# A change to a kernel

A Trainium2 kernel in Tile for eight cores. Each change is traced through the code before it is run; then its result is given, and at the end why.

## The inputs

From the reference program:

~~~python
kernel_name = 'mk_flamingo_gated_d1_seqx_r4_5eb448'
~~~

The reference program's inputs, by name, type and shape, before any split over the cores:

~~~text
x: bfloat16 [16, 128, 512]
ctx_2048: bfloat16 [16, 128, 512]
g_xattn: bfloat16 [1]
g_ffn: bfloat16 [1]
L0_xattn_Wq: bfloat16 [128, 128]
L0_xattn_bq: bfloat16 [128]
L0_xattn_Wk: bfloat16 [128, 128]
L0_xattn_bk: bfloat16 [128]
L0_xattn_Wv: bfloat16 [128, 128]
L0_xattn_bv: bfloat16 [128]
L0_xattn_Wo: bfloat16 [128, 128]
L0_xattn_bo: bfloat16 [128]
L0_ffn_W_up: bfloat16 [2048, 512]
L0_ffn_W_gate: bfloat16 [2048, 512]
L0_ffn_W_down: bfloat16 [512, 2048]
~~~

## The kernel

This version passes the check below.

~~~python
import numpy as np
import ml_dtypes
from concourse import bass, mybir
from concourse.kernels.custom_comms.operand import get_peer_info
from concourse.libnrt import ArmIdentity
F32 = mybir.dt.float32
BF16 = mybir.dt.bfloat16
I32 = mybir.dt.int32
ALU = mybir.AluOpType
ACTF = mybir.ActivationFunctionType
AX = mybir.AxisListType
CORES = ("core_a", "core_b", "hbm")
NB = 2
C = 128
T = 512
H = 8
HC = 16
EPS = 1e-5
QEPS = 1e-8
SAFE_SQ = (60.0 * 4.0) ** 2
def input_shard_spec():
    return {
        "x": (CORES, None, None),
        "ctx_2048": (CORES, None, None),
        "L0_ffn_W_up": (CORES, None),
        "L0_ffn_W_gate": (CORES, None),
        "L0_ffn_W_down": (None, CORES),
    }
def _constants():
    M = np.zeros((128, 2, 128), np.float32)
    for g in range(2):
        for j in range(4):
            for c in range(HC):
                o = 16 * (4 * g + j)
                M[o + c, g, 32 * j + c] = 1.0
                if c < 8:
                    M[o + c + 8, g, 32 * j + 16 + c] = -1.0
                else:
                    M[o + c - 8, g, 32 * j + 16 + c] = 1.0
    n = np.arange(128)
    SD = ((n[:, None] // 32 == n[None, :] // 32) & (n[:, None] % 16 == n[None, :] % 16)).astype(np.float32)
    ident = np.eye(128, dtype=np.float32)
    inv = (1.0 / 10000.0 ** (np.arange(0, HC, 2, dtype=np.float32) / HC)).astype(np.float32)
    f = np.arange(T, dtype=np.float32)[:, None] * inv[None, :]
    f = np.concatenate([f, f], axis=-1).astype(np.float32)
    CS = np.zeros((128, T), np.float32)
    for j in range(4):
        CS[32 * j : 32 * j + 16] = np.cos(f).T
        CS[32 * j + 16 : 32 * j + 32] = np.sin(f).T
    SUM = np.where(n[None, :] % 32 < 16, SD, 0.0)
    ROW = np.zeros((128, 2), np.float32)
    ROW[:, 0] = n % 32 < 16
    ROW[:, 1] = n % 32 == 16
    NS = (n[:, None] // 32 == np.arange(4)[None, :]).astype(np.float32)
    blk = np.concatenate([M.reshape(128, 256), CS, SD, ident, SUM, ROW, NS], axis=1)
    return blk.astype(ml_dtypes.bfloat16)
def kernel(tc, ins, outs):
    nc = tc.nc
    x, ctx = ins["x"], ins["ctx_2048"]
    out = outs[0]
    cblk = _constants()
    NCB = cblk.shape[1]
    cdram = nc.inline_tensor(cblk, name="kconst")
    from contextlib import ExitStack
    ET = mybir.EngineType
    with ExitStack() as es:
        es.enter_context(tc.manual_schedule(engines={ET.PE, ET.DVE, ET.Activation, ET.Pool}))
        sb = es.enter_context(tc.sbuf_pool(name="sb", bufs=1))
        pp = es.enter_context(tc.sbuf_pool(name="pp", bufs=2))
        ppp = es.enter_context(tc.sbuf_pool(name="ppp", bufs=6))
        ps_s = es.enter_context(tc.psum_pool(name="ps_s", bufs=2))
        ps_v = es.enter_context(tc.psum_pool(name="ps_v", bufs=1))
        ps_f = es.enter_context(tc.psum_pool(name="ps_f", bufs=3))
        def S(shape, dt, name, pool=None):
            return (pool or sb).tile(shape, dt, name=name)
        def F(shape=(128, 512), dt=F32):
            return ps_f.tile(list(shape), dt, name="f")
        def PVt(shape=(128, 512), dt=F32):
            return ps_v.tile(list(shape), dt, name="pv")
        wz = S([128, 512], BF16, "wz")
        nc.vector.memset(wz[:], 0.0)
        mhalf = S([128, 1], F32, "mhalf")
        nc.gpsimd.memset(mhalf[:], -0.5)
        groups = [list(range(8))]
        wall = [S([128, 8, 1024], BF16, f"wall{i}") for i in range(3)]
        allpart = S([1, 8, 3], F32, "allpart")
        allnm = S([128, 8, 2], F32, "allnm")
        wcm = tc.collective(
            replica_groups=groups, shared_outs=[w[:] for w in wall] + [allpart[:], allnm[:]], sems=5
        )
        xt = [S([128, T], BF16, f"x{b}") for b in range(NB)]
        ct = [S([128, T], BF16, f"c{b}") for b in range(NB)]
        kc = S([128, 1024], BF16, "kc")
        kc3 = S([128, NCB - 1024], BF16, "kc3")
        wsm = {k: S([128, 128], BF16, k) for k in ("Wk", "Wq", "Wv", "Wo")}
        wu_n = S([128, 2, T], BF16, "wu_n")
        wg_n = S([128, 2, T], BF16, "wg_n")
        wd_n = S([128, 4, 256], BF16, "wd_n")
        bias = {k: S([128, 1], BF16, k) for k in ("bk", "bq", "bv", "bo")}
        def load(dst, src, q=nc.sync):
            q.dma_start(out=dst, in_=src)
        wu_d = ins["L0_ffn_W_up"].rearrange("(a p) d -> p a d", p=128)
        load(kc[:, 0:256], cdram[:, 0:256], nc.scalar)
        load(ct[0][:], ctx[0], nc.scalar)
        load(bias["bk"][:], ins["L0_xattn_bk"][:].unsqueeze(1), nc.gpsimd)
        load(bias["bq"][:], ins["L0_xattn_bq"][:].unsqueeze(1), nc.gpsimd)
        load(xt[0][:], x[0])
        load(wsm["Wk"][:], ins["L0_xattn_Wk"][:, :])
        load(wsm["Wq"][:], ins["L0_xattn_Wq"][:, :])
        load(kc[:, 256:1024], cdram[:, 256:1024])
        load(wu_n[:, 0, :], wu_d[:, 0, :])
        load(wu_n[:, 1, :], wu_d[:, 1, :])
        load(xt[1][:], x[1])
        load(wsm["Wv"][:], ins["L0_xattn_Wv"][:, :])
        load(wg_n[:], ins["L0_ffn_W_gate"].rearrange("(a p) d -> p a d", p=128))
        load(wd_n[:], ins["L0_ffn_W_down"].rearrange("(a p) e -> p a e", p=128))
        load(wsm["Wo"][:], ins["L0_xattn_Wo"][:, :])
        load(ct[1][:], ctx[1])
        load(kc3[:], cdram[:, 1024:NCB])
        V = [S([128, 4, H, 32], BF16, f"V{b}") for b in range(NB)]
        for b in range(NB):
            nc.gpsimd.memset(V[b][:, :, :, 16:32], 0.0)
            nc.gpsimd.memset(V[b][:, :, :, 16:17], 1.0)
        ones = S([128, 128], F32, "ones")
        nc.gpsimd.memset(ones[:], 1.0)
        onesb = S([128, 1], BF16, "onesb")
        nc.gpsimd.memset(onesb[:], 1.0)
        cM = kc[:, 0:256]
        cCS = kc[:, 256:768]
        cSD = kc[:, 768:896]
        cI = kc[:, 896:1024]
        cSUM = kc3[:, 0:128]
        cROW = kc3[:, 128:130]
        cNS = kc3[:, 130:134]
        pw = PVt()
        def warm(n, cols=512):
            for _ in range(n):
                nc.tensor.matmul(pw[:, 0:cols], lhsT=wz[:, 0:128], rhs=wz[:, 0:cols])
        class LN:
            def __init__(self, src, dst):
                self.src, self.dst = src, dst
            def stats(self):
                st = S([128, 6], F32, "st", pp)
                self.mv = S([128, 2], F32, "mv", pp)
                ve = S([128, 1], F32, "ve", pp)
                self.rs = S([128, 1], F32, "rs", pp)
                nc.vector.bn_stats(out=st[:], in_=self.src)
                nc.vector.bn_aggr(out=self.mv[:], in_=st[:])
                nc.vector.tensor_scalar(ve[:], self.mv[:, 1:2], EPS, None, ALU.add)
                nc.gpsimd.tensor_tensor(self.rs[:], ve[:], mhalf[:], ALU.pow)
            def apply(self):
                nc.vector.tensor_scalar(self.dst, self.src, self.mv[:, 0:1], self.rs[:], ALU.subtract, ALU.mult)
        xn = [S([128, T], BF16, f"xn{b}") for b in range(NB)]
        Q = [S([128, 2, T], BF16, f"Q{b}") for b in range(NB)]
        K = [S([128, 2, T], BF16, f"K{b}") for b in range(NB)]
        wvT = S([128, 128], BF16, "wvT")
        woT = S([128, 128], BF16, "woT")
        wkT = S([128, 256], BF16, "wkT")
        wqT = S([128, 256], BF16, "wqT")
        bqk = S([128, 4], F32, "bqk")
        st_ = {}
        def prep(w, r):
            p = F()
            nc.tensor.matmul(p[:, 0:256], lhsT=wsm[w][:], rhs=cM)
            nc.scalar.activation(r[:], p[:, 0:256], ACTF.Copy)
        def biases():
            pb = F()
            for i, k in enumerate(("bq", "bk")):
                for g in range(2):
                    nc.tensor.matmul(pb[:, 2 * i + g : 2 * i + g + 1], lhsT=cM[:, 128 * g : 128 * g + 128], rhs=bias[k][:])
            return pb
        def transpose_w(w, dst):
            p = F((128, 128), BF16)
            nc.tensor.transpose(p[:], wsm[w][:], cI)
            nc.vector.tensor_copy(dst[:], p[:])
        def transpose_pe(w):
            p = st_["t"] = F((128, 128), BF16)
            nc.tensor.transpose(p[:], wsm[w][:], cI)
        def transpose_copy(dst):
            nc.vector.tensor_copy(dst[:], st_.pop("t")[:])
        def k_proj(b, g):
            p = st_["k", b, g] = F()
            nc.tensor.matmul(p[:], lhsT=wkT[:, 128 * g : 128 * g + 128], rhs=ct[b][:])
        def k_rope(b, g):
            kr = st_["kr", b, g] = S([128, T], BF16, "kr", pp)
            nc.vector.scalar_tensor_tensor(kr[:], st_.pop(("k", b, g))[:], bqk[:, 2 + g : 3 + g], cCS, ALU.add, ALU.mult)
        def k_sum(b, g):
            p = st_["s", b, g] = F()
            nc.tensor.matmul(p[:], lhsT=cSD, rhs=st_.pop(("kr", b, g))[:])
        def k_copy(b, g, act=False):
            p = st_.pop(("s", b, g))
            if act:
                nc.scalar.activation(K[b][:, g, :], p[:], ACTF.Copy)
            else:
                nc.vector.tensor_copy(K[b][:, g, :], p[:])
        def k_rope_half(h):
            p = st_["k", 0, 0]
            if h == 0:
                st_["kr", 0, 0] = S([128, T], BF16, "kr", pp)
            c = slice(256 * h, 256 * h + 256)
            nc.vector.scalar_tensor_tensor(st_["kr", 0, 0][:, c], p[:, c], bqk[:, 2:3], cCS[:, c], ALU.add, ALU.mult)
        def k_sum_half(h):
            c = slice(256 * h, 256 * h + 256)
            p = st_["s", h] = F()
            nc.tensor.matmul(p[:, 0:256], lhsT=cSD, rhs=st_["kr", 0, 0][:, c])
        def k_copy_half(h, act):
            p = st_.pop(("s", h))
            c = slice(256 * h, 256 * h + 256)
            if act:
                nc.scalar.activation(K[0][:, 0, c], p[:, 0:256], ACTF.Copy)
            else:
                nc.vector.tensor_copy(K[0][:, 0, c], p[:, 0:256])
        def q_proj(b, g):
            p = st_["q", b, g] = take()
            nc.tensor.matmul(p[:], lhsT=wqT[:, 128 * g : 128 * g + 128], rhs=xn[b][:])
        def q_rope(b, g):
            nc.vector.scalar_tensor_tensor(
                Q[b][:, g, :], st_.pop(("q", b, g))[:], bqk[:, g : g + 1], cCS, ALU.add, ALU.mult
            )
        def idle(n):
            st_["d"] = F()
            nc.tensor.matmul(st_["d"][:, 0:n], lhsT=wz[:, 0:128], rhs=wz[:, 0:n])
        def take():
            return st_.pop("d") if "d" in st_ else F()
        def v_proj(b):
            p = st_["v", b] = take()
            for sc in range(4):
                nc.tensor.matmul(p[:, 128 * sc : 128 * sc + 128], lhsT=ct[b][:, 128 * sc : 128 * sc + 128], rhs=wvT[:])
        def v_copy(b):
            nc.vector.tensor_copy(V[b][:, :, :, 0:16], st_.pop(("v", b))[:].rearrange("p (s h c) -> p s h c", s=4, h=H))
        att = [S([128, 4, H, HC], BF16, f"att{b}") for b in range(NB)]
        def unit(u):
            b, r = divmod(u, 16)
            g, r = divmod(r, 8)
            return (b, g) + divmod(r, 4)
        def score_mm(u, dsts):
            b, g, pr, sc = unit(u)
            for jj in range(2):
                j = 2 * pr + jj
                nc.tensor.matmul(
                    dsts[jj],
                    lhsT=K[b][32 * j : 32 * j + 32, g, 128 * sc : 128 * sc + 128],
                    rhs=Q[b][32 * j : 32 * j + 32, g, :],
                )
        def scores(u):
            s = st_["sc", u] = ps_s.tile([128, 2, 512], F32, name="sc")
            score_mm(u, [s[:, 0, :], s[:, 1, :]])
        def exps(u):
            P = st_["P", u] = S([128, 2, T], BF16, "P", ppp)
            nc.scalar.activation(P[:], st_.pop(("sc", u))[:], ACTF.Exp, scale=0.25)
        def pv_mm(u, P, PV):
            b, g, pr, sc = unit(u)
            for jj in range(2):
                j = 2 * pr + jj
                for t in range(4):
                    nc.tensor.matmul(
                        PV[:, t, j, :],
                        lhsT=P[:, jj, 128 * t : 128 * t + 128],
                        rhs=V[b][:, sc, 4 * g + j, :],
                        start=(pr, sc, jj, t) == (0, 0, 0, 0),
                        stop=(pr, sc, jj, t) == (1, 3, 1, 3),
                        skip_group_check=True,
                    )
        def pv(u, keep=0):
            b, g, pr, sc = unit(u)
            def zeros():
                if keep:
                    nc.tensor.matmul(
                        st_["PVt"][:, 0:keep], lhsT=wz[:, 0:128], rhs=wz[:, 0:keep],
                        start=False, stop=False, skip_group_check=True,
                    )
            if (pr, sc) == (0, 0):
                st_["PVt"] = PVt()
                st_["PV"] = st_["PVt"][:].rearrange("p (t j c) -> p t j c", t=4, j=4)
            if (pr, sc) == (1, 3):
                zeros()
            pv_mm(u, st_.pop(("P", u)), st_["PV"])
            if (pr, sc) != (1, 3):
                zeros()
        def norm_from(b, g, PV):
            rec = S([128, 4, 4, 1], F32, "rec", pp)
            nc.vector.reciprocal(rec[:], PV[:, :, :, 16:17])
            nc.vector.tensor_tensor(
                att[b][:, :, 4 * g : 4 * g + 4, :],
                PV[:, :, :, 0:16],
                rec[:].to_broadcast([128, 4, 4, 16]),
                ALU.mult,
            )
        def norm(b, g):
            norm_from(b, g, st_.pop("PV"))
        wsh = (wu_n, wg_n, wd_n)
        part = S([128, 4], F32, "part")
        junk = S([128, 1024], BF16, "junk")
        def wabs_up(a):
            nc.scalar.activation(junk[:, 0:512], wu_n[:, a, :], ACTF.Abs, accum_out=part[:, 3 * a : 3 * a + 1])
        def wabs_dve(i):
            nc.vector.tensor_reduce(
                part[:, i : i + 1], wsh[i][:].rearrange("p a d -> p (a d)"), AX.X, ALU.add, apply_absolute_value=True
            )
        part1 = S([1, 3], F32, "part1")
        def part_add():
            nc.vector.tensor_tensor(part[:, 0:1], part[:, 0:1], part[:, 3:4], ALU.add)
        def part_sum():
            p = st_["ps"] = F()
            nc.tensor.matmul(p[0:1, 0:3], lhsT=ones[:, 0:1], rhs=part[:, 0:3])
        def part_gather():
            nc.vector.tensor_copy(part1[:], st_.pop("ps")[0:1, 0:3])
            inc = wcc.remote_dma_broadcast_einops(allpart[:], part1[:], remote_sem=wcc.sems[3], repeat="R p f -> S p R f")
            wcc.wait_inc(wcc.sems[3], inc, acquire=[allpart[:]])
        scl = S([128, 3], F32, "scl")
        th = S([128, 3], F32, "th")
        nth = S([128, 3], F32, "nth")
        su2 = S([128, 1], F32, "su2")
        def scales():
            pq = F()
            nc.tensor.matmul(pq[:, 0:24], lhsT=ones[0:1, :], rhs=allpart[:].rearrange("p r f -> p (r f)"))
            tot = S([128, 3], F32, "tot")
            nc.vector.tensor_reduce(tot[:], pq[:, 0:24].rearrange("p (r f) -> p f r", f=3), AX.X, ALU.add)
            nc.vector.tensor_scalar(scl[:], tot[:], 1.0 / (2048 * 512), QEPS, ALU.mult, ALU.add)
            nc.vector.tensor_scalar(nth[:], scl[:], -0.5, None, ALU.mult)
            nc.vector.tensor_scalar(th[:], scl[:], 0.5, None, ALU.mult)
            nc.vector.tensor_scalar(su2[:], scl[:, 0:1], 0.5, None, ALU.mult)
        wq_loc = [S([128, 1024], BF16, f"wl{i}") for i in range(3)]
        def quant_t(i, part_):
            w = wsh[i]
            if part_ == 0:
                st_["w", i] = F((128, 1024), BF16)
            p = st_["w", i]
            if i < 2:
                pv_ = p[:].rearrange("p (k e) -> p k e", k=4)
                a = part_
                for k in range(4):
                    nc.tensor.transpose(pv_[:, k, 128 * a : 128 * a + 128], w[:, a, 128 * k : 128 * k + 128], cI)
            else:
                pv_ = p[:].rearrange("p (h d) -> p h d", h=2)
                for a in (2 * part_, 2 * part_ + 1):
                    for hh in range(2):
                        nc.tensor.transpose(pv_[:, hh, 128 * a : 128 * a + 128], w[:, a, 128 * hh : 128 * hh + 128], cI)
        def quant_neg(i):
            p = st_["w", i]
            ng = st_["ng"] = S([128, 1024], BF16, "ng", pp)
            nc.vector.tensor_scalar(ng[:], p[:], nth[:, i : i + 1], -1.0, ALU.is_lt, ALU.mult)
        def quant_pos(i):
            p = st_.pop(("w", i))
            ng = st_.pop("ng")
            nc.vector.scalar_tensor_tensor(wq_loc[i][:], p[:], th[:, i : i + 1], ng[:], ALU.is_gt, ALU.add)
        def wgather(i):
            inc = wcc.remote_dma_broadcast_einops(
                wall[i][:], wq_loc[i][:], remote_sem=wcc.sems[i], repeat="R p f -> S p R f"
            )
            wcc.wait_inc(wcc.sems[i], inc, acquire=[wall[i][:]])
        wu = wall[0][:].rearrange("p r (k e) -> p r k e", k=4)
        wg = wall[1][:].rearrange("p r (k e) -> p r k e", k=4)
        wd = wall[2][:].rearrange("p r (h d) -> p r h d", h=2)
        g2 = S([128, 2], BF16, "g2")
        tg = S([128, 2], F32, "tg")
        fsc = S([128, 2], F32, "fsc")
        def small_loads():
            nc.gpsimd.dma_start(out=g2[:, 0:1], in_=ins["g_xattn"][:].unsqueeze(0).to_broadcast([128, 1]))
            nc.gpsimd.dma_start(out=g2[:, 1:2], in_=ins["g_ffn"][:].unsqueeze(0).to_broadcast([128, 1]))
            for k in ("bv", "bo"):
                nc.gpsimd.dma_start(out=bias[k][:], in_=ins["L0_xattn_" + k][:].unsqueeze(1))
        def fscale():
            fin = S([128, 2], F32, "fin")
            nc.vector.tensor_tensor(fin[:, 0:1], scl[:, 0:1], scl[:, 1:2], ALU.mult)
            nc.vector.tensor_scalar(fin[:, 1:2], fin[:, 0:1], scl[:, 2:3], 0.5, ALU.mult, ALU.mult)
            nc.vector.tensor_tensor(fsc[:, 0:1], fin[:, 1:2], tg[:, 1:2], ALU.mult)
            nc.vector.tensor_scalar(fsc[:, 1:2], scl[:, 1:2], scl[:, 2:3], tg[:, 1:2], ALU.mult, ALU.mult)
        xb = [S([128, T], F32, f"xb{b}") for b in range(NB)]
        def residual_bias():
            pbo = F()
            nc.tensor.matmul(pbo[:, 0:1], lhsT=woT[:], rhs=bias["bv"][:])
            bo2 = S([128, 1], F32, "bo2")
            nc.vector.scalar_tensor_tensor(bo2[:], pbo[:, 0:1], 1.0, bias["bo"][:], ALU.mult, ALU.add)
            bo3 = S([128, 1], F32, "bo3")
            nc.vector.tensor_tensor(bo3[:], bo2[:], tg[:, 0:1], ALU.mult)
            for b in range(NB):
                nc.gpsimd.tensor_scalar(xb[b][:], xt[b][:], bo3[:], None, ALU.add)
        x1 = [S([128, T], F32, f"x1{b}") for b in range(NB)]
        xn2T = [S([128, 4, 128], BF16, f"xn2T{b}") for b in range(NB)]
        def post(b, P1):
            p = P1((128, 4, 128), BF16)
            for t in range(4):
                nc.tensor.transpose(p[:, t, :], att[b][:, t, :, :].rearrange("p h c -> p (h c)"), cI)
            aT = S([128, T], BF16, "aT", pp)
            nc.vector.tensor_copy(aT[:], p[:].rearrange("p t c -> p (t c)"))
            yield
            po = P1()
            nc.tensor.matmul(po[:], lhsT=woT[:], rhs=aT[:])
            nc.vector.scalar_tensor_tensor(x1[b][:], po[:], tg[:, 0:1], xb[b][:], ALU.mult, ALU.add)
            xn2 = S([128, T], BF16, "xn2", pp)
            ln = LN(x1[b][:], xn2[:])
            ln.stats()
            yield
            ln.apply()
            yield
            p = P1((128, 4, 128), BF16)
            for k in range(4):
                nc.tensor.transpose(p[:, k, :], xn2[:, 128 * k : 128 * k + 128], cI)
            nc.vector.tensor_copy(xn2T[b][:], p[:])
            yield
        ob = [S([128, T], BF16, f"ob{b}") for b in range(NB)]
        class FFN:
            def __init__(self, b, last):
                self.b, self.H, self.last = b, {}, last
                self.acc = None
            def ug_pieces(self, q):
                def alloc():
                    u_ = ps_s.tile([128, 512], F32, name="sc") if self.last else F()
                    g_ = F()
                    self.U, self.G = u_[:], g_[:]
                def piece(m, i):
                    if m == 0 and i == 0:
                        alloc()
                    W, dst = ((wu, self.U), (wg, self.G))[m]
                    r, hh = 2 * q + i // 2, i % 2
                    for k in range(4):
                        nc.tensor.matmul(
                            dst[:, 128 * i : 128 * i + 128],
                            lhsT=W[:, r, k, 128 * hh : 128 * hh + 128],
                            rhs=xn2T[self.b][:, k, :],
                            start=(k == 0),
                            stop=(k == 3),
                        )
                    if m == 0 and i == 3:
                        if self.last:
                            self.A = S([128, 512], BF16, "Sl", pp)
                            nc.scalar.activation(self.A[:], self.U, ACTF.Silu, scale=scl[:, 0:1])
                        else:
                            self.Th = S([128, 512], F32, "Th", pp)
                            nc.scalar.activation(self.Th[:], self.U, ACTF.Tanh, scale=su2[:])
                    if m == 1 and i == 1 and not self.last:
                        self.A = S([128, 512], F32, "A", pp)
                        nc.vector.scalar_tensor_tensor(self.A[:], self.Th[:], 1.0, self.U, ALU.add, ALU.mult)
                    if m == 1 and i == 3:
                        Hh = self.H[q] = S([128, 512], BF16, f"Hh{q}", pp)
                        nc.vector.tensor_tensor(Hh[:], self.A[:], self.G, ALU.mult)
                return [lambda m=m, i=i: piece(m, i) for m in range(2) for i in range(4)]
            def down_pieces(self):
                w = 256 if self.last else 512
                def piece(h, q, i):
                    if (q, i) == (0, 0):
                        self.acc = (F, PVt)[h]((128, w))
                    r, hh = 2 * q + i // 2, i % 2
                    nc.tensor.matmul(
                        self.acc[:], lhsT=self.H[q][:, 128 * i : 128 * i + 128], rhs=wd[:, r, hh, w * h : w * h + w],
                        start=(q == 0 and i == 0), stop=(q == 3 and i == 3),
                    )
                    if q == 3 and i == 3:
                        nc.vector.scalar_tensor_tensor(
                            ob[self.b][:, w * h : w * h + w], self.acc[:], fsc[:, self.last : self.last + 1],
                            x1[self.b][:, w * h : w * h + w], ALU.mult, ALU.add,
                        )
                return [lambda h=h, q=q, i=i: piece(h, q, i) for h in range(512 // w) for q in range(4) for i in range(4)]
        sq = {(b, i): S([128, 2, T], BF16, f"sq{b}{i}") for b in range(NB) for i in range(2)}
        nm = S([128, 2], F32, "nm")
        flag = S([1, 1], I32, "flag")
        def square(b, i, eng):
            src = (Q, K)[i][b]
            eng.tensor_tensor(sq[b, i][:], src[:], src[:], ALU.mult)
        def norms(b):
            if b == 0:
                st_["nn"] = F()
            pn = st_["nn"][:, 0:128].rearrange("p (i b g t h) -> p i b g t h", i=2, b=2, g=2, t=4)
            for i in range(2):
                for g in range(2):
                    for t in range(4):
                        nc.tensor.matmul(
                            pn[:, i, b, g, t, :], lhsT=sq[b, i][:, g, 128 * t : 128 * t + 128], rhs=cNS,
                            start=(b, i, g, t) == (0, 0, 0, 0), stop=(b, i, g, t) == (1, 1, 1, 3), skip_group_check=True,
                        )
        def norm_gather():
            nc.vector.tensor_reduce(nm[:], st_.pop("nn")[:, 0:128].rearrange("p (i f) -> p i f", i=2), AX.X, ALU.max)
            nc.vector.tensor_scalar(nm[:], nm[:], 1e18, None, ALU.min)
            inc = wcc.remote_dma_broadcast_einops(allnm[:], nm[:], remote_sem=wcc.sems[4], repeat="R p f -> S p R f")
            wcc.wait_inc(wcc.sems[4], inc, acquire=[allnm[:]])
        gm = S([128, 2], BF16, "gm")
        def guard_max():
            nc.vector.tensor_reduce(gm[:], allnm[:].rearrange("p r i -> p i r"), AX.X, ALU.max)
        def guard():
            pt = F()
            for i in range(2):
                nc.tensor.matmul(pt[0:1, 128 * i : 128 * i + 128], lhsT=gm[:, i : i + 1], rhs=cI)
            qk = S([1, 2], F32, "qk")
            nc.vector.tensor_reduce(qk[:], pt[0:1, 0:256].rearrange("p (a b) -> p a b", a=2), AX.X, ALU.max)
            safe = S([1, 1], F32, "safe")
            nc.vector.tensor_scalar(safe[:], qk[:, 0:1], qk[:, 1:2], SAFE_SQ, ALU.mult, ALU.is_le)
            nc.vector.tensor_scalar(flag[:], safe[:], -1.0, 1.0, ALU.mult, ALU.add)
        Qs = S([128, T], BF16, "Qs")
        mxw = S([128, 4, 128], BF16, "mxw")
        def exact_max(b, g):
            p = F()
            nc.tensor.matmul(p[:], lhsT=cSUM, rhs=Q[b][:, g, :])
            nc.vector.tensor_copy(Qs[:], p[:])
            nc.vector.tensor_scalar(K[b][:, g, :], K[b][:, g, :], cROW[:, 0:1], cROW[:, 1:2], ALU.mult, ALU.add)
            nc.vector.memset(mxw[:], 0.0)
            for j in range(4):
                for t in range(4):
                    p = F()
                    nc.tensor.matmul(
                        p[:],
                        lhsT=Qs[32 * j : 32 * j + 32, 128 * t : 128 * t + 128],
                        rhs=K[b][32 * j : 32 * j + 32, g, :],
                    )
                    mt = S([128, 1], F32, "mt", pp)
                    nc.vector.tensor_reduce(mt[:], p[:], AX.X, ALU.max)
                    nc.vector.tensor_scalar(mxw[:, t, 32 * j + 16 : 32 * j + 17], mt[:], -1.0, None, ALU.mult)
            p = F()
            for t in range(4):
                nc.tensor.matmul(p[:, 128 * t : 128 * t + 128], lhsT=mxw[:, t, :], rhs=cI)
            nc.vector.tensor_tensor(Q[b][:, g, :], Qs[:], p[:], ALU.add)
        def run(gen):
            for _ in gen:
                pass
        warm(5)
        ln0 = LN(xt[0][:], xn[0][:])
        ln0.stats()
        wcc = wcm.__enter__()
        small_loads()
        prep("Wk", wkT)
        warm(1)
        pb = biases()
        prep("Wq", wqT)
        nc.vector.tensor_copy(bqk[:], pb[:, 0:4])
        q0 = ps_s.tile([128, 512], F32, name="sc")
        k0 = ps_s.tile([128, 512], F32, name="sc")
        st_["k", 0, 0] = k0
        st_["q", 0, 0] = q0
        nc.tensor.matmul(k0[:], lhsT=wkT[:, 0:128], rhs=ct[0][:])
        ln0.apply()
        k_rope_half(0)
        wabs_up(0)
        nc.tensor.matmul(q0[:], lhsT=wqT[:, 0:128], rhs=xn[0][:])
        warm(1, 256)
        q_rope(0, 0)
        k_sum_half(0)
        k_copy_half(0, True)
        wabs_up(1)
        transpose_pe("Wv")
        warm(1)
        k_rope_half(1)
        scores(0)
        transpose_copy(wvT)
        k_sum_half(1)
        ln1 = LN(xt[1][:], xn[1][:])
        k_copy_half(1, False)
        f0, f1 = FFN(0, 0), FFN(1, 1)
        fill = {u: [] for u in range(33)}
        cols = {u: 0 for u in range(33)}
        COLS = {k_proj: 512, k_sum: 512, q_proj: 512, v_proj: 512, quant_t: 512, norms: 64}
        def at(u, fn, *a):
            fill[u].append(lambda: fn(*a))
            cols[u] += COLS.get(fn, 0)
        def tanh_g():
            nc.scalar.activation(tg[:], g2[:], ACTF.Tanh)
        po0 = post(0, F)
        at(0, v_proj, 0); at(0, v_copy, 0); at(0, wabs_dve, 1)
        at(1, k_proj, 0, 1); at(1, k_rope, 0, 1)
        at(2, wabs_dve, 2); at(2, part_add)
        at(3, q_proj, 0, 1)
        at(4, part_sum); at(4, part_gather); at(4, q_rope, 0, 1); at(4, tanh_g)
        at(5, k_sum, 0, 1); at(5, k_copy, 0, 1); at(5, quant_t, 0, 0); at(5, ln1.stats)
        at(6, quant_t, 0, 1); at(6, scales); at(6, quant_neg, 0); at(6, square, 0, 1, nc.gpsimd)
        at(7, transpose_pe, "Wo"); at(7, transpose_copy, woT)
        at(8, norm, 0, 0); at(8, ln1.apply); at(8, quant_pos, 0); at(8, wgather, 0)
        at(8, square, 0, 0, nc.gpsimd)
        at(9, idle, 256); at(9, v_proj, 1); at(9, k_proj, 1, 0); at(9, v_copy, 1); at(9, k_rope, 1, 0)
        at(11, q_proj, 1, 0); at(11, q_rope, 1, 0)
        at(12, k_sum, 1, 0); at(12, k_copy, 1, 0); at(12, quant_t, 1, 0)
        at(13, quant_t, 1, 1); at(13, quant_neg, 1); at(13, quant_pos, 1); at(13, wgather, 1)
        at(14, k_proj, 1, 1); at(14, residual_bias)
        at(16, norm, 0, 1); at(16, k_rope, 1, 1)
        at(17, idle, 128); at(17, q_proj, 1, 1); at(17, next, po0)
        at(18, next, po0); at(18, q_rope, 1, 1); at(18, next, po0)
        at(19, k_sum, 1, 1); at(19, k_copy, 1, 1)
        at(20, quant_t, 2, 0)
        at(20, square, 1, 1, nc.gpsimd); at(20, square, 1, 0, nc.gpsimd)
        at(21, next, po0); at(21, quant_t, 2, 1); at(21, quant_neg, 2); at(21, quant_pos, 2); at(21, wgather, 2)
        at(22, fscale)
        at(24, norm, 1, 0)
        cols[18] += 512
        pieces = []
        for q in range(4):
            pieces += f0.ug_pieces(q)
        for slot in range(22, 32):
            n = 6 if slot == 22 else 4 * (slot % 2 == 0)
            for _ in range(n):
                fill[slot].append(pieces.pop(0))
        keep, spare = {}, 0
        for u in range(33):
            spare = min(spare + cols[u] - 512, 512)
            keep[u] = max(0, -spare)
            spare = max(spare, 0)
        for u in range(22):
            exps(u)
            scores(u + 1)
            late = u in (9, 17, 18)
            if u > 0 and not late:
                pv(u - 1, keep[u])
            for fn in fill[u]:
                fn()
            if late:
                pv(u - 1, keep[u])
        for u in range(22, 32, 2):
            if u > 22:
                scores(u)
            scores(u + 1)
            exps(u)
            exps(u + 1)
            if u > 22:
                pv(u - 2)
            pv(u - 1)
            for fn in fill[u] + fill[u + 1]:
                fn()
        pv(30)
        pv(31)
        norm(1, 1)
        rest = pieces
        rest += f0.down_pieces()
        def go(n):
            for _ in range(n):
                if rest:
                    rest.pop(0)()
        p1 = post(1, PVt)
        go(5)
        next(p1)
        go(2)
        next(p1)
        go(15)
        next(p1)
        next(p1)
        norms(0)
        norms(1)
        norm_gather()
        go(100)
        wcm.__exit__(None, None, None)
        allo = [S([128, 1 + b, 8, T // (1 + b)], BF16, f"allo{b}") for b in range(NB)]
        again = [S([128, 8, T], BF16, f"again{b}") for b in range(NB)]
        occ = es.enter_context(
            tc.collective(
                replica_groups=groups, shared_outs=[a[:] for a in allo + again], sems=6
            )
        )
        arms = [ArmIdentity(k, n=128) for k in range(128)]
        place = {a.logical: a.pa for a in arms}
        outv = out.rearrange("(r b) c t -> b c r t", b=NB)
        def gather(b, pieces, direct):
            ob_, all_ = ob[b], allo[b]
            w = all_.shape[-1]
            for arm in tc.SwitchCoreId([ET.Pool, ET.SP], n=128):
                rank = arm.logical % 8
                root = place[arm.logical - rank]
                peer = get_peer_info(arm.pa, root)
                for sem, h, rows in pieces:
                    cs = slice(w * h, w * h + w)
                    if rank or not direct:
                        occ.remote_dma(
                            all_[rows, h, rank, :], ob_[rows, cs], remote_sem=occ.sems[sem], pid=peer.peer_pid,
                            routing_id=peer.peer_routing_id, dma_engine_mask=peer.peer_dma_mask,
                        )
                if rank:
                    continue
                inc = sum(
                    bin(get_peer_info(place[arm.logical + r], root).peer_dma_mask).count("1") for r in range(direct, 8)
                )
                for sem, h, rows in pieces:
                    cs = slice(w * h, w * h + w)
                    if direct and rows.start == 0:
                        nc.sync.dma_start(out=outv[b][:, 0, cs], in_=ob_[:, cs])
                    occ.wait_inc(occ.sems[sem], inc, acquire=[all_[rows, h]])
                    nc.sync.dma_start(out=outv[b][rows, direct:8, cs], in_=all_[rows, h, direct:8, :])
        def gather_again(b):
            all_, sem = again[b][:], occ.sems[4 + b]
            inc = occ.remote_dma_broadcast_einops(all_, ob[b][:], remote_sem=sem, repeat="R p f -> S p R f")
            occ.wait_inc(sem, inc, acquire=[all_])
            nc.sync.dma_start(out=outv[b], in_=all_)
        silu_first = S([128, 1], F32, "silu_first")
        nc.scalar.activation(silu_first[:], mhalf[:], ACTF.Silu)
        gather(0, [(0, 0, slice(0, C))], 0)
        rest = []
        for q in range(4):
            rest += f1.ug_pieces(q)
        rest += f1.down_pieces()
        guard_max()
        go(20)
        guard()
        go(100)
        gather(1, [(1, 0, slice(0, C)), (2, 1, slice(0, C // 2)), (3, 1, slice(C // 2, C))], 1)
        fval = nc.values_load(
            flag[0:1, 0:1], engines=[ET.PE, ET.DVE, ET.Activation, ET.Pool, ET.SP], min_val=0, max_val=1
        )
        with tc.If(fval != 0):
            for b in range(NB):
                for g in range(2):
                    exact_max(b, g)
                for u in range(16 * b, 16 * b + 16):
                    scores(u)
                    exps(u)
                    pv(u)
                    if u % 8 == 7:
                        norm(b, u % 16 // 8)
                run(post(b, PVt))
                f = FFN(b, 1)
                for q in range(4):
                    for piece in f.ug_pieces(q):
                        piece()
                for piece in f.down_pieces():
                    piece()
                gather_again(b)
~~~

## The check

Each version is built for the chip and then run in the instruction-level simulator with its race detector on. The run must end, and the outputs must be finite and agree with the reference within bounds. A version can fail by a data race, a semaphore race, a deadlock, NaN or inf, wrong values, a read of memory that it has not written, or a refusal by the build. The simulator fills memory that was never written with NaN and refuses most reads of bytes that still belong to an earlier tile. Tile gives a tile its slot at its first write; tiles of one tag take their slots in the order in which the code first writes them, while other ready work may be reordered; a deadlock over slots is found when the kernel is built. The race detector takes semaphore waits and drains, with what follows from them, as order. Queue order serves between TensorE's matmuls and transposes, except in the row-tile case below; on another engine it does not order a compute instruction's write after an earlier compute instruction's read, whatever the distance. It also counts as data races, when nothing orders them, two engines on one PSUM bank and 32-partition quadrant, reads included; two matmuls from different row tiles of one tiling mode into one bank and quadrant; and two Pool instructions in which different Q7 cores both read or both write the same 16 partitions, the cores being counted from each operand's start partition. A wait on an engine's compute instruction covers its earlier compute instructions. Most reads of SBUF or PSUM bytes last written under another tensor's name are refused, padding included.

## Change 1, to the kernel above

~~~diff
--- before.py
+++ after.py
@@ -583,8 +583,7 @@
         for q in range(4):
             pieces += f0.ug_pieces(q)
         for slot in range(22, 32):
-            n = 6 if slot == 22 else 4 * (slot % 2 == 0)
-            for _ in range(n):
+            for _ in range({22: 6, 30: 3}.get(slot, 4) if slot % 2 == 0 else 0):
                 fill[slot].append(pieces.pop(0))
         keep, spare = {}, 0
         for u in range(33):
@@ -615,24 +614,23 @@
         pv(30)
         pv(31)
         norm(1, 1)
-        rest = pieces
-        rest += f0.down_pieces()
-        def go(n):
-            for _ in range(n):
-                if rest:
-                    rest.pop(0)()
+        down0 = f0.down_pieces()
+        def go(steps, n):
+            for _ in range(min(n, len(steps))):
+                steps.pop(0)()
         p1 = post(1, PVt)
-        go(5)
+        go(down0, 4)
         next(p1)
-        go(2)
+        go(pieces, 2)
         next(p1)
-        go(15)
+        go(pieces, 6)
         next(p1)
+        go(down0, 8)
         next(p1)
+        go(pieces, 3)
         norms(0)
         norms(1)
         norm_gather()
-        go(100)
         wcm.__exit__(None, None, None)
         allo = [S([128, 1 + b, 8, T // (1 + b)], BF16, f"allo{b}") for b in range(NB)]
         again = [S([128, 8, T], BF16, f"again{b}") for b in range(NB)]
@@ -676,15 +674,16 @@
             nc.sync.dma_start(out=outv[b], in_=all_)
         silu_first = S([128, 1], F32, "silu_first")
         nc.scalar.activation(silu_first[:], mhalf[:], ACTF.Silu)
+        for q in range(4):
+            pieces += f1.ug_pieces(q)
+        pieces += f1.down_pieces()
+        go(pieces, 4)
+        go(down0, 4)
         gather(0, [(0, 0, slice(0, C))], 0)
-        rest = []
-        for q in range(4):
-            rest += f1.ug_pieces(q)
-        rest += f1.down_pieces()
         guard_max()
-        go(20)
+        go(pieces, 16)
         guard()
-        go(100)
+        go(pieces, 100)
         gather(1, [(1, 0, slice(0, C)), (2, 1, slice(0, C // 2)), (3, 1, slice(C // 2, C))], 1)
         fval = nc.values_load(
             flag[0:1, 0:1], engines=[ET.PE, ET.DVE, ET.Activation, ET.Pool, ET.SP], min_val=0, max_val=1
~~~

### Trace

1. The hunks, in order.
 - Fill loop: slot 30 takes 3 pieces of `f0` instead of 4; slots 22, 24, 26 and 28 keep 6, 4, 4, 4; odd slots take none. This touches `pieces` and the PSUM tag `f` (3 slots).
 - Tail after `norm(1, 1)`: `rest` splits into `pieces` and `down0`, `go` takes a list, and the interleaving with `post(1, PVt)` and `norms` is new. It touches tags `f` and `pv`, `wall[2]`, `H[q]` and `nn`. `go(100)` before `wcm.__exit__` is removed.
 - After `silu_first`: `f1` pieces are appended to `pieces`, then come `go(pieces, 4)` and `go(down0, 4)`, then `gather(0, ...)`. This touches tags `sc` and `f`, and `ob[0]`.
 - The later calls become `go(pieces, 16)`, `guard()`, `go(pieces, 100)`.

2. Counts. `ug_pieces` gives 8 per q, so `f0` has 32 pieces, numbered 0 to 31. The slots consume 6+4+4+4+3 = 21, so 0 to 20 are done; piece 20 is q=2, m=1, i=0. Eleven remain, and the tail takes 2+6+3 = 11, so the list is empty before `pieces += f1.ug_pieces(q)`. `down_pieces` with `last` 0 has w = 512, one h, and 16 pieces; 4+8+4 = 16, so all run. `f1` has 32 + 2*16 = 64: 4, then 16, then 44 under the 100. Nothing is lost or repeated.

3. Names. Is `rest` still read, or `pieces` clobbered? Every printed use of `rest` is replaced. `gather(b, pieces, direct)` has its own parameter, which shadows only inside it. `go` pops from the list it is given, bounded by `min(n, len(steps))`. The closures bind m, i, h, q as defaults.

4. Operands of the early down pieces. Is `H[q]` created before it is read? `H[q]` is set at m=1, i=3, that is pieces 7, 15, 23, 31.
 - `go(down0, 4)` uses q=0: H[0] from piece 7.
 - `go(pieces, 2)` runs 21 and 22; `go(pieces, 6)` runs 23 to 28, so H[2] exists.
 - `go(down0, 8)` uses q=1 and q=2: H[1] from 15, H[2] from 23.
 - `go(pieces, 3)` runs 29, 30, 31, giving H[3].
 - The last `go(down0, 4)` uses q=3.
 No KeyError and no unwritten read.

5. `wall[2]` is first read earlier now, by `wd[:, r, hh, ...]`. `wgather(2)` is in slot 21 with `wcc.wait_inc(..., acquire=[wall[2]])`, so the read waits on it. The peers' sends depend on work up to slot 21, which precedes any down piece on every core; no cross-core cycle forms.

6. PSUM tag `f`, three slots; this is the tight place. At the end of the slot loop U2 and G2 are live (first written by pieces 16 and 20). The third slot's earlier users are U1 or G1, finished by A1 and the H[1] product at piece 15.
 - The first down piece writes acc in the third slot. U2, G2, acc now fill the tag.
 - Pieces 21 to 23 allocate nothing: A2 at 21 is U2's last read, H[2] at 23 is G2's last.
 - Piece 24 writes U3 in U2's slot; piece 28 writes G3 in G2's slot. Each release precedes in code, on DVE, and needs no later PE work.
 - `post(1, PVt)` uses tag `pv`, not `f`.
 - `norms(0)` writes `nn` while acc is still open. U3 was last read by A3 at piece 29, so one slot is free; G3 is released by piece 31's product.
 So at most three are live at any time.

7. Would `nn` be forced onto acc's slot? In order of first write the tiles are U2, G2, acc, U3, G3, nn; a strict rotation by three would give nn the slot of acc, whose last matmuls come after `norms` on PE, and that would be a build-time deadlock. The allocator, however, takes slots from a pool of free ones at first write and emits wait conditions, so it can give nn the slot U3 vacated. The question closes on that allocation rule; it remains the one dependence on how slots are chosen.

8. Accumulation in acc. It is [128, 512] fp32, one bank, started only at (q, i) = (0, 0) and stopped at (3, 3). Between its matmuls others with `start=True` go to the banks of U3, G3, nn, `pv` and `sc`. The Trainium skill's PSUM page states that `first_mm` clears bits over the output's 2 KiB bank only, in the quadrants written, so acc's partial sum survives. No tile shares its bank while it lives. Crossing `wcm.__exit__` and the `occ` entry does not write it.

9. Tag `pv`, one slot. PV of (1, 1) is last read in `norm(1, 1)`; then `post` writes its transposes, `po`, and the xn2 transposes in turn, each copied or read by DVE before the next. The down pieces of `f0` have h = 0 only, hence `F`. `f1`'s h=1 takes `PVt` much later. Closed.

10. DVE and Activation order. The H[2] product now sits between `ln.stats()` and `ln.apply()`; it needs only A2 and G2. Piece 27's Tanh needs U3. `apply` waits on Pool's `pow`. PE's `po` waits on `aT`, which DVE writes without needing later PE work. The pp tags `A` and `Th` have two buffers, and A2 is consumed at 23 before A3 at 29. No cycle.

11. `f1`'s first four pieces. They write only U, from `ps_s` tag `sc`, whose earlier tiles end at `exps(31)`. They read `wall[0]` and `xn2T[1]`, copied by the fourth `next(p1)`. `g_ = F()` is only named at piece 0; its first write is piece 4, inside `go(pieces, 16)`, after acc has been stopped. Silu writes `Sl` from `scl`. Reads of `wall` after the collective's exit are ordinary SBUF reads of data already acquired, and no printed line writes `wall` afterwards.

12. `ob[0]`. The last down piece issues the DVE write of `ob[b]` from `self.acc`, `fsc`, `x1[0]`; it now follows the entry of `occ` but precedes `gather(0, ...)` in code. So the remote DMAs see it as a tracked write to wait for. `gather_again` reads it later still. Arrival semaphores and counts in `gather` are untouched.

13. The guard. `norms` and `norm_gather` still precede `wcm.__exit__`; `sq` was filled in slots 6, 8 and 20. `guard()` still follows 20 pieces of `f1`: q0, q1 and q2's U. `pt` takes an `f` slot with acc, nn and earlier G's released by prior DVE reads. Nothing after it changes.

14. Weighing. Counts, operands, live slots, accumulation and gather order close. The riskiest access is `nn`'s first write while acc is held for four more matmuls; piece 29's `self.A` write, U3's last read, frees a slot for it. A rotation of slots instead of a free pool would be the way to a deadlock. The forecast is a pass.

Verdict before the run: it passes the check (chance of passing: 77 in 100).

### Result

The version passed the check.

## Why change 1 passed

A near version deadlocked:

~~~text
concourse.bass_interp.DeadlockException: Deadlock detected!
Tile f_1029 (needed by I-1030, InstMatmult from kernel.py::468) is waiting for a slot of tag 'f' (without tag= or offset=, a tile's tag is its name) of pool 'ps_f' (bufs=3); all of that tag's slots are held by f_1004, f_1005, f_964.
If the tiles on a line above must be live at the same time, raise bufs= for their tag or give some of them another tag.
Core 0, ins I-1031, InstMatmult from kernel.py::468 deadlocked waiting for instruction I-1030, InstMatmult from kernel.py::468 to start in instruction I-1031
[cut]
~~~

From that version to this one:

~~~diff
--- before.py
+++ after.py
@@ -626,10 +626,10 @@
         go(pieces, 6)
         next(p1)
+        go(down0, 8)
+        next(p1)
+        go(pieces, 3)
         norms(0)
         norms(1)
         norm_gather()
-        go(down0, 8)
-        next(p1)
-        go(pieces, 3)
         wcm.__exit__(None, None, None)
         allo = [S([128, 1 + b, 8, T // (1 + b)], BF16, f"allo{b}") for b in range(NB)]
~~~

The tightest place is tag `f`, which has three slots. The first `go(down0, 4)` writes `self.acc`, and that slot is held until down piece (3, 3), which runs in the `go(down0, 4)` after `silu_first`. Pieces 24 and 28, both inside `go(pieces, 6)`, first write U and G of q=3. So acc, U and G fill the tag.

`norms(0)` then needs a slot for `st_["nn"]`. What frees one is `go(pieces, 3)` standing before it: piece 29 issues the `self.A` product, the last read of U, and piece 31 issues the `Hh` product, the last read of G. When `nn` is first written, only acc has to be live.

The near version called `norms(0)` with pieces 29 to 31 still to come. Its message says f_1029 waits while f_1004, f_1005 and f_964 hold all slots. Counted from the header of the first diff, line 468 is the matmul in `norms`, so f_1029 is nn. f_1004 and f_1005 are the U and G of q=3, which `alloc()` makes one after the other, and f_964 is acc. The releasing reads came after nn's matmuls in the code, and `tc.manual_schedule` keeps PE and DVE in that order, so the build found a cycle.

The rule is from the message and the check: a tag's tiles are first written in code order, and a tile waits while all of that tag's slots are held. Whether moving `go(pieces, 3)` alone would suffice was not run.

On a chip. No chip run of this version is shown, and a pass in the simulator leaves that open.

The trace in hindsight. The forecast was right. Steps 6 and 7 decided it: step 6 counted acc, U3 and G3 as three live tiles and named pieces 29 and 31 as the reads that release U3 and G3 before `nn`. The near version's message confirms that count from the other side. No step's conclusion is false, but step 8's list of banks leaves out that of G2, which pieces 21 to 23 write while acc is open; it is another bank than acc's. Step 7 rested in part on how the allocator picks a slot; the pass settles that nn is not forced to wait for acc.

To carry over. When pieces of work that share one PSUM tag are reordered around a long-lived accumulator, count the tiles live at each first write and check that the last reads that free a slot come earlier in the code.
